# Start-up constant loading split and moved behind the first layer norms, and second-pair projections spread over four PSUM banks

A Trainium2 kernel in raw Bass, reviewed for correctness before it was run.

## The reference

~~~python
import numpy as np
import jax
import jax.numpy as jnp
def _softmax(x, axis=-1):
    return jax.nn.softmax(x, axis=axis)
def _gelu(x):
    return jax.nn.gelu(x, approximate=True)
def _silu(x):
    return jax.nn.silu(x)
def _sigmoid(x):
    return jax.nn.sigmoid(x)
def _layernorm(x, axis=-1, eps=1e-05):
    m = jnp.mean(x, axis=axis, keepdims=True)
    v = jnp.var(x, axis=axis, keepdims=True)
    return (x - m) / jnp.sqrt(v + eps)
def _scatter_add(tgt, idx, src, axis=0):
    return tgt.at[idx].add(src)
def _segment_sum(src, seg, n):
    return jax.ops.segment_sum(src, seg, n)
kernel_name = 'mk_recurrent_d1_jaxref_r8_4167d1'
def setup_inputs(seed: int=0):
    np.random.seed(seed)
    _w = jnp.asarray
    def _L0_attn_setup():
        import jax, jax.numpy as jnp
        import numpy as np
        L, H, D, DH, DF = (4, 16, 128, 64, 512)
        B, S = (4, 128)
        def layer_norm(x, g, b):
            mu = jnp.mean(x, axis=-1, keepdims=True)
            var = jnp.mean((x - mu) ** 2, axis=-1, keepdims=True)
            return (x - mu) * jax.lax.rsqrt(var + 1e-05) * g + b
        def pos_encoding(seq_len, d):
            pos = jnp.arange(seq_len - 1, -1, -1, dtype=jnp.float32)
            freq = 1.0 / 10000.0 ** (jnp.arange(0, d, 2, dtype=jnp.float32) / d)
            ang = pos[:, None] * freq[None, :]
            return jnp.concatenate([jnp.sin(ang), jnp.cos(ang)], axis=-1)
        key = jax.random.key(seed)
        ks = jax.random.split(key, 16)
        s = 0.02
        return {'x': jax.random.normal(ks[0], (B, S, D), jnp.float32), 'W_qkv': jax.random.normal(ks[1], (L, D, 3 * H * DH), jnp.float32) * s, 'W_r': jax.random.normal(ks[2], (L, D, H * DH), jnp.float32) * s, 'W_o': jax.random.normal(ks[3], (L, H * DH, D), jnp.float32) * s, 'u': jax.random.normal(ks[4], (H, DH), jnp.float32) * s, 'v': jax.random.normal(ks[5], (H, DH), jnp.float32) * s, 'ln1_g': jnp.ones((L, D), jnp.float32), 'ln1_b': jnp.zeros((L, D), jnp.float32), 'W_ff1': jax.random.normal(ks[6], (L, D, DF), jnp.float32) * s, 'b_ff1': jnp.zeros((L, DF), jnp.float32), 'W_ff2': jax.random.normal(ks[7], (L, DF, D), jnp.float32) * s, 'b_ff2': jnp.zeros((L, D), jnp.float32), 'ln2_g': jnp.ones((L, D), jnp.float32), 'ln2_b': jnp.zeros((L, D), jnp.float32)}
    _L0_attn_in = _L0_attn_setup()
    def _L0_ffn_setup():
        import jax, jax.numpy as jnp
        import numpy as np
        K = 2
        key = jax.random.key(seed)
        ks = jax.random.split(key, 6)
        B, S, D, U, E = (2, 256, 128, 512, 8)
        return {'x': jax.random.normal(ks[0], (B, S, D), dtype=jnp.float32), 'w_router': jax.random.normal(ks[1], (E, D), dtype=jnp.float32), 'w_up': jax.random.normal(ks[2], (E, U, D), dtype=jnp.float32), 'b_up': jax.random.normal(ks[3], (E, U), dtype=jnp.float32), 'w_down': jax.random.normal(ks[4], (E, D, U), dtype=jnp.float32), 'b_down': jax.random.normal(ks[5], (E, D), dtype=jnp.float32)}
    _L0_ffn_in = _L0_ffn_setup()
    _d = {'L0_attn_x': _L0_attn_in['x'], 'L0_attn_W_qkv': _L0_attn_in['W_qkv'], 'L0_attn_W_r': _L0_attn_in['W_r'], 'L0_attn_W_o': _L0_attn_in['W_o'], 'L0_attn_u': _L0_attn_in['u'], 'L0_attn_v': _L0_attn_in['v'], 'L0_attn_ln1_g': _L0_attn_in['ln1_g'], 'L0_attn_ln1_b': _L0_attn_in['ln1_b'], 'L0_attn_W_ff1': _L0_attn_in['W_ff1'], 'L0_attn_b_ff1': _L0_attn_in['b_ff1'], 'L0_attn_W_ff2': _L0_attn_in['W_ff2'], 'L0_attn_b_ff2': _L0_attn_in['b_ff2'], 'L0_attn_ln2_g': _L0_attn_in['ln2_g'], 'L0_attn_ln2_b': _L0_attn_in['ln2_b'], 'L0_ffn_w_router': _L0_ffn_in['w_router'], 'L0_ffn_w_up': _L0_ffn_in['w_up'], 'L0_ffn_b_up': _L0_ffn_in['b_up'], 'L0_ffn_w_down': _L0_ffn_in['w_down'], 'L0_ffn_b_down': _L0_ffn_in['b_down']}
    _x0 = _d['L0_attn_x']
    _d['L0_attn_x'] = jax.random.normal(jax.random.fold_in(jax.random.key(seed), 1), (2, 1024, 128), dtype=_x0.dtype)
    del _x0
    return _d
def reference(L0_attn_x, L0_attn_W_qkv, L0_attn_W_r, L0_attn_W_o, L0_attn_u, L0_attn_v, L0_attn_ln1_g, L0_attn_ln1_b, L0_attn_W_ff1, L0_attn_b_ff1, L0_attn_W_ff2, L0_attn_b_ff2, L0_attn_ln2_g, L0_attn_ln2_b, L0_ffn_w_router, L0_ffn_w_up, L0_ffn_b_up, L0_ffn_w_down, L0_ffn_b_down):
    def _L0_attn_ref(x, W_qkv, W_r, W_o, u, v, ln1_g, ln1_b, W_ff1, b_ff1, W_ff2, b_ff2, ln2_g, ln2_b):
        import jax, jax.numpy as jnp
        import numpy as np
        L, H, D, DH, DF = (4, 16, 128, 64, 512)
        B, S = (4, 128)
        def layer_norm(x, g, b):
            mu = jnp.mean(x, axis=-1, keepdims=True)
            var = jnp.mean((x - mu) ** 2, axis=-1, keepdims=True)
            return (x - mu) * jax.lax.rsqrt(var + 1e-05) * g + b
        def pos_encoding(seq_len, d):
            pos = jnp.arange(seq_len - 1, -1, -1, dtype=jnp.float32)
            freq = 1.0 / 10000.0 ** (jnp.arange(0, d, 2, dtype=jnp.float32) / d)
            ang = pos[:, None] * freq[None, :]
            return jnp.concatenate([jnp.sin(ang), jnp.cos(ang)], axis=-1)
        b, s_len, _ = x.shape
        r = pos_encoding(s_len, D)
        h = x
        inv_sqrt_d = 1.0 / jnp.sqrt(jnp.float32(DH))
        for i in range(L):
            qkv = h @ W_qkv[i]
            q, k, val = jnp.split(qkv, 3, axis=-1)
            q = q.reshape(b, s_len, H, DH)
            k = k.reshape(b, s_len, H, DH)
            val = val.reshape(b, s_len, H, DH)
            kr = (r @ W_r[i]).reshape(s_len, H, DH)
            AC = jnp.einsum('bqhd,bkhd->bhqk', q + u, k)
            BD = jnp.einsum('bqhd,khd->bhqk', q + v, kr)
            prob = jax.nn.softmax((AC + BD) * inv_sqrt_d, axis=-1)
            vec = jnp.einsum('bhqk,bkhd->bqhd', prob, val).reshape(b, s_len, H * DH)
            h = layer_norm(h + vec @ W_o[i], ln1_g[i], ln1_b[i])
            ff = jax.nn.relu(h @ W_ff1[i] + b_ff1[i]) @ W_ff2[i] + b_ff2[i]
            h = layer_norm(ff, ln2_g[i], ln2_b[i])
        return h
    def _L0_ffn_ref(x, w_router, w_up, b_up, w_down, b_down):
        import jax, jax.numpy as jnp
        import numpy as np
        K = 2
        logits = jnp.einsum('bsd,ed->bse', x, w_router)
        top_logits, idx = jax.lax.top_k(logits, K)
        router_weights = jax.nn.softmax(top_logits, axis=-1)
        h = jnp.einsum('eud,bsd->bseu', w_up, x) + b_up[None, None]
        h = jax.nn.gelu(h, approximate=False)
        y = jnp.einsum('edu,bseu->bsed', w_down, h) + b_down[None, None]
        y_k = jnp.take_along_axis(y, idx[..., None], axis=2)
        out = jnp.einsum('bskd,bsk->bsd', y_k, router_weights)
        return out
    x = L0_attn_x
    xn = _layernorm(x, axis=-1)
    s = _L0_attn_ref(xn, L0_attn_W_qkv, L0_attn_W_r, L0_attn_W_o, L0_attn_u, L0_attn_v, L0_attn_ln1_g, L0_attn_ln1_b, L0_attn_W_ff1, L0_attn_b_ff1, L0_attn_W_ff2, L0_attn_b_ff2, L0_attn_ln2_g, L0_attn_ln2_b)
    g = _silu(_L0_ffn_ref(xn, L0_ffn_w_router, L0_ffn_w_up, L0_ffn_b_up, L0_ffn_w_down, L0_ffn_b_down))
    x = x + s * g
    return x
_drawn_inputs = setup_inputs
def setup_inputs(seed=0):
    import zlib
    import numpy as np
    out = dict(_drawn_inputs(seed))
    spreads = {'L0_attn_ln1_g': (1.0, 0.2),
     'L0_attn_ln1_b': (0.0, 0.1),
     'L0_attn_b_ff1': (0.0, 0.1),
     'L0_attn_b_ff2': (0.0, 0.1),
     'L0_attn_ln2_g': (1.0, 0.2),
     'L0_attn_ln2_b': (0.0, 0.1)}
    factors = {'L0_attn_W_r': 177.495, 'L0_attn_u': 200.0, 'L0_attn_v': 188.149, 'L0_ffn_b_down': 8.0}
    for name, (base, spread) in spreads.items():
        noise = np.random.default_rng([zlib.crc32(name.encode()), seed]).standard_normal(out[name].shape)
        drawn = base * np.exp(spread * noise) if base else spread * noise
        out[name] = jnp.asarray(drawn.astype(out[name].dtype))
    for name, factor in factors.items():
        out[name] = (out[name] * factor).astype(out[name].dtype)
    return out
~~~

## The kernel before

This version passed the check below.

Parts that the change does not touch are left out, as marked.

~~~python
from contextlib import ExitStack
import concourse.bass as bass
from concourse import mybir
LAYERS, BATCH, SEQ, D, HEADS, DH, FF = 4, 2, 1024, 128, 16, 64, 512
EXPERTS, UP = 8, 512
PAIRS = HEADS // 2
KT = SEQ // 128
HALF = 512
TOK = BATCH * SEQ
MX_TILES = 32
PROJ = [("k", 0), ("k", 1), ("q", 0), ("q", 1)]
PROJ_AT = {6: 0, 8: 1, 11: 2, 13: 3}
MX_AT = ["", "", "", "bc", "abc", "abc", "ab", "abc", "ab", "abc", "abc", "ab", "abc", "ab", "abc", "a"]
FIRST_MX_AT = ["abc", "abc", "ab", "", "", "abc", "abc", "abc", "abc", "abc", "abc", "abc", "abc", "abc", "abc", "ab"]
BEFORE = 24
POOL_BOTH = (4, 5, 9, 11, 12, 14)
DONE = 8 * (HEADS - 2)
RC_AT = 7
SPLIT_AT = 4
EXP0 = 64
TAIL_AT = 1
SUM_AT = 9
def build(nc, a, out_t):
    f32 = mybir.dt.float32
    f32r = mybir.dt.float32r
    ALU = mybir.AluOpType
    ACT = mybir.ActivationFunctionType
    AX = mybir.AxisListType.X
    SCALE = DH ** -0.5
    EPS = 1e-5
    ctx = ExitStack()
    with ctx:
        def sb(name, shape, dt=f32):
            return ctx.enter_context(nc.sbuf_tensor(name, shape, dt))
        def sem(name):
            return ctx.enter_context(nc.semaphore(name))
        xn_dram = nc.dram_tensor("xn_scratch", [BATCH + 1, D, SEQ], f32).ap()
        g_dram = nc.dram_tensor("gate_scratch", [BATCH, D, SEQ], f32).ap()
        route_dram = nc.dram_tensor("route_scratch", [EXPERTS, TOK], f32).ap()
        v_dram = nc.dram_tensor("v_scratch", [KT, 128, HEADS * DH], f32).ap()
        c_dram = nc.dram_tensor("c_scratch", [HEADS, 2, SEQ], f32).ap()
        rowsum_dram = nc.dram_tensor("rowsum_scratch", [PAIRS, 2, SEQ], f32).ap()
# ... lines 43 to 119 left out
        cmp_b = gate_b[0][:, 1024:2048].rearrange("p (t e j) -> p t e j", t=16, e=EXPERTS)
        sel_last_raw = gate_b[1][0:4, 1024:1152]
        sel_raw = gate_b[1][0:2 * HEADS, 0:1024]
        bank = [ctx.enter_context(nc.psum_tensor(f"bank{i}", [128, HALF], f32)) for i in range(4)]
        mxp = ctx.enter_context(nc.psum_tensor("mxp", [128, 2, HALF], f32))
        pv = ctx.enter_context(nc.psum_tensor("pv", [128, HALF], f32))
        pj = ctx.enter_context(nc.psum_tensor("pj", [128, HALF], f32))
        acc_bank = [pv, pj]
        first_bank = [pj, pv, bank[2], bank[3]]
        consts = sem("consts_loaded")
        ready0 = sem("constants_ready")
        seeded = sem("semaphores_seeded")
        x_in = sem("x_loaded")
        ln_t, ln_var, ln_rs, ln_y, ln_b, ln_out = (sem(s) for s in (
            "ln_transposed", "ln_variance", "ln_rstd", "ln_normalised", "ln_back", "ln_out"))
        dve_chain, act_chain = sem("dve_chain"), sem("act_chain")
        xn_out = sem("xn_stored")
        lg_done, route_ln, route_ex, route_g, route_tr, route_cp, route_out = (sem(s) for s in (
            "logits", "route_sub", "route_exp", "route_gates", "route_transposed", "route_copied", "route_stored"))
# ... lines 139 to 168 left out
        SEEDS = [(exp_done, EXP0 + 4), (pv_done, 2), (add_done[0], 2), (add_done[1], 2), (sum_cp, 1), (pv_ev, 1),
                 (sum_mm, 3), (sum_out, 1), (k2_rows, 1), (qm_rows, 1), (score_tiles, 1), (mx_mm, 1), (mx_red, 2),
                 (st_done, 1), (op_done, 1), (f2_mm, 1),
                 (proj, 1), (w_split, 1), (m_row[0], 1), (m_row[1], 1),
                 (mo_acc, 8), (gelu_done, 4), (down_done, 2), (fin_done, 2), (res_out, 16)]
        block = ctx.enter_context(nc.Block())
        @block.sync
        def _(sp):
            for s, k in SEEDS:
                sp.sem_inc(s, k)
            sp.sem_inc(seeded, 1)
            sp.dma_start(xT, a["xT"][:, 0:SEQ]).then_inc(x_in, 16)
            sp.dma_start(ident[:, :], a["ident"]).then_inc(consts, 16)
            sp.dma_start(w_rt[:, :], a["w_routerT"]).then_inc(consts, 16)
            sp.dma_start(tie[:, :, :], a["tie"]).then_inc(consts, 16)
            sp.dma_start(st_rT, a["rT"]).then_inc(consts, 16)
            sp.dma_start(sel_raw, a["sel"]).then_inc(consts, 16)
            sp.dma_start(sel_last_raw, a["sel_last"]).then_inc(consts, 16)
            sp.wait_ge(ln_t, 2)
            sp.dma_start(xT, a["xT"][:, SEQ:TOK]).then_inc(x_in, 16)
            for b in range(BATCH):
                sp.wait_ge(ln_out, 2 * (b + 1))
                sp.dma_start(xn_dram[b], xn[:, b * SEQ:(b + 1) * SEQ]).then_inc(xn_out, 16)
            def expert_weights(s, e):
                sp.dma_start(e_up[s], a["w_upT"][e]).then_inc(e_in[s], 16)
                sp.dma_start(e_dn[s], a["w_downT"][e].rearrange("(c p) d -> p c d", p=128)).then_inc(e_in[s], 16)
                sp.dma_start(bias_e[:, s, :], a["bias_e"][e]).then_inc(e_in[s], 16)
            def load_c_weights(l, wk, u, wr, v):
# ... lines 197 to 199 left out
                sp.dma_start(v, a["v"].broadcast_to([128, SEQ])).then_inc(cw_in, 16)
            sp.dma_start(xn_dram[BATCH], xn[:, 0:SEQ]).then_inc(xn_out, 16)
            for e in range(2):
                expert_weights(e, e)
# ... lines 204 to 206 left out
            sp.wait_ge(route_out, 16)
            sp.wait_ge(ready0, 3)
            for e in range(2):
                sp.dma_start(gate_b[e], route_dram[e:e + 1, :].broadcast_to([128, TOK])).then_inc(gate_in[e], 16)
            with sp.Fori(1, EXPERTS // 2) as ep:
                for s in range(2):
# ... lines 213 to 215 left out
                    sp.dma_start(gate_b[s], route_dram[bass.ds(e, 1), :].broadcast_to([128, TOK])).then_inc(gate_in[s], 16)
            sp.wait_ge(xn_out, 16 * BATCH + 16)
            sp.wait_ge(xn_split, 1)
            sp.wait_ge(lg_done, 1)
            sp.dma_start(hT[:, :], xn_dram[0]).then_inc(h_in, 16)
            def load_w(m, l, p):
                sp.wait_ge(w_split, m + 1)
# ... lines 223 to 226 left out
            def raw(x):
                return x.bitcast(f32)
            def k2_tile(m, s, c_rows=None):
                sp.wait_ge(lo_done, 4 * m + 2)
                for h in range(2):
                    sp.dma_start(raw(k2[0:64, s, h, :]), raw(kq_hi[64 * h:64 * h + 64, 0, :])).then_inc(k2_rows, 16)
                    if c_rows:
                        c_rows(h)
            def qm_tile(m):
                sp.wait_ge(lo_done, 4 * m + 4)
                sp.wait_ge(mx_mm, 32 * m + 1)
                for h in range(2):
# ... lines 239 to 289 left out
            with sp.Fori(0, BATCH) as b:
                with sp.Fori(0, LAYERS) as l:
# ... lines 292 to 294 left out
                    sp.wait_ge(seeded, 1)
                    sp.dma_start(st_rT, a["rT"]).then_inc(layer_in, 16)
                    load_w(g * PAIRS + 1, l, 1)
                    sp.dma_start(st_wv, a["W_qkv"][l, :, 2 * SEQ:3 * SEQ]).then_inc(layer_in, 16)
# ... lines 299 to 316 left out
                    sp.wait_ge(c_out, 32 * g + 32)
                    sp.wait_ge(g_out, 16 * BATCH)
                    sp.wait_ge(res_out, 16 * b + 16)
                    m_rows(g * PAIRS, 0, 0)
# ... lines 321 to 323 left out
                    k2_tile(g * PAIRS + 1, 1, c_from_dram(1, 1))
                    sp.wait_ge(lo_done, 4 * (g * PAIRS + 1) + 4)
                    rest_tiles(1)
                    load_w(g * PAIRS + 2, l, 2)
# ... lines 328 to 353 left out
                sp.wait_ge(seeded, 1)
                sp.dma_start(st_x, a["xT"].rearrange("d (b n) -> d b n", b=BATCH)[:, b, :]).then_inc(fin_in, 16)
                sp.dma_start(st_wv, g_dram[b]).then_inc(fin_in, 16)
                sp.wait_ge(fin_done, 2 * b + 3)
                sp.wait_ge(seeded, 1)
                sp.dma_start(hT[:, :], xn_dram[b + 1]).then_inc(h_in, 16)
                sp.wait_ge(fin_done, 2 * b + 4)
                sp.wait_ge(seeded, 1)
                sp.dma_start(out_t.rearrange("d (b n) -> d b n", b=BATCH)[:, b, :], st_out).then_inc(res_out, 16)
            sp.wait_ge(res_out, BATCH * 16 + 16)
            sp.wait_ge(h_in, BATCH * 16 + 16)
        @block.tensor
        def _(pe):
            def ln(H, half):
                for i in range(4):
                    t = half * 4 + i
                    last = nc.tensor.transpose(mxp[:, half, i * 128:(i + 1) * 128], xT[:, t * 128:(t + 1) * 128], ident[:, :])
                last.then_inc(ln_t, 1)
            def ln_back(H, half):
                pe.wait_ge(ln_y, H + 1)
                for i in range(4):
                    last = nc.tensor.transpose(mxp[:, half, i * 128:(i + 1) * 128], yT[:, half * 4 + i, :], ident[:, :])
                last.then_inc(ln_b, 1)
            pe.wait_ge(seeded, 1)
            pe.wait_ge(consts, 96)
            for b in range(BATCH):
                pe.wait_ge(x_in, 16 * (b + 1))
                for half in range(2):
                    if b:
                        pe.wait_ge(ln_out, half + 1)
                    ln(2 * b + half, half)
                for half in range(2):
                    ln_back(2 * b + half, half)
            pe.wait_ge(ln_out, 4)
            for t in range(16):
                last = nc.tensor.matmul(mxp[:, 0, t * EXPERTS:(t + 1) * EXPERTS], xn[:, t * 128:(t + 1) * 128],
                                        w_rt[:, :], start=True, stop=True)
            last.then_inc(lg_done, 1)
            pe.wait_ge(route_g, 1)
            for t in range(16):
                last = nc.tensor.transpose(bank[t // 4][0:EXPERTS, (t % 4) * 128:(t % 4 + 1) * 128], lg[:, t, :], ident[:, :])
                if t % 4 == 3:
                    last.then_inc(route_tr, 1)
            pe.wait_ge(route_cp, 4)
            pe.wait_ge(xn_split, 1)
            with pe.Fori(0, EXPERTS // 2) as ep:
# ... lines 400 to 424 left out
                for u in range(8):
                    if u < 7:
                        up(u + 1)
                    down(u)
            def project(m, i, after=(), dst=pj):
                kind, c = PROJ[i]
                if i in after:
                    pe.wait_ge(lo_done, 4 * m + i)
                cols = slice(c * HALF, (c + 1) * HALF)
                w = 1 if kind == "k" else 0
# ... lines 435 to 464 left out
            def unit(g, p, s, prev=True, proj2=True, nxt=True):
# ... lines 466 to 468 left out
                for step in range(16):
# ... lines 470 to 501 left out
                    if prev and step == TAIL_AT:
                        if nxt:
                            pe.wait_ge(lo_done, 4 * n + 8)
                        pe.wait_ge(sum_cp, 2 * n)
                        sums(n - 1, 1)
                    if step == SUM_AT:
                        if proj2:
                            pe.wait_ge(lo_done, 4 * n + 10)
                        pe.wait_ge(sum_cp, 2 * n + 1)
                        sums(n, 0)
            with pe.Fori(0, BATCH) as b:
                with pe.Fori(0, LAYERS) as l:
                    g = b * LAYERS + l
                    n0 = g * PAIRS
                    pe.wait_ge(ln_out, 4 * g + 4)
                    pe.wait_ge(w_split, n0 + 2)
                    for i in range(4):
                        if i < 2:
# ... lines 520 to 531 left out
                    for i in range(16):
                        if i >= 4:
                            pe.wait_ge(v_ev, 16 * g + i - 3)
                        b_i = (i + 2) % 4
                        if i in (2, 3):
                            pe.wait_ge(c_lo_done, 2 * g + i - 1)
                        if i in (0, 1):
                            pe.wait_ge(lo_done, 4 * n0 + i + 3)
                        ks, cs = slice((i // 2) * 128, (i // 2 + 1) * 128), slice((i % 2) * HALF, (i % 2 + 1) * HALF)
                        nc.tensor.matmul(bank[b_i][:, :], h_hi[:, ks], wv_hi[:, cs], start=True, stop=False)
                        nc.tensor.matmul(bank[b_i][:, :], h_hi[:, ks], wv_lo[:, cs], start=False, stop=False)
                        nc.tensor.matmul(bank[b_i][:, :], h_lo[:, ks], wv_hi[:, cs], start=False, stop=True).then_inc(v_mm, 1)
                        if i >= 8:
                            for _ in range(2):
                                max_tile(n0, 0, t)
                                t += 1
                    pe.wait_ge(w_split, n0 + 3)
                    for i in range(4):
                        pe.wait_ge(lo_done, 4 * (n0 + 1) + max(i - 1, 0))
                        project(n0 + 1, i, dst=acc_bank[1 - i % 2])
                        for _ in range(2):
                            max_tile(n0, 0, t)
                            t += 1
                    pe.wait_ge(v_ev, 16 * g + 16)
                    pe.wait_ge(lo_done, 4 * (n0 + 1) + 4)
                    scores(n0, 0, 0)
                    scores(n0, 0, 1)
                    with pe.Fori(0, 1) as p:
                        unit(g, p, 0, prev=False)
                    with pe.Fori(0, 2) as j:
                        unit(g, j * 2 + 1, 1)
                        unit(g, j * 2 + 2, 0)
                    with pe.Fori(5, 6) as p:
# ... lines 565 to 567 left out
                    with pe.Fori(7, 8) as p:
                        unit(g, p, 1, proj2=False, nxt=False)
                    pe.wait_ge(sum_cp, 2 * (n0 + 7) + 2)
                    sums(n0 + 7, 1)
                    pe.wait_ge(rrow_in, 32 * g + 32)
                    pe.wait_ge(exp_done, EXP0 + 32 * (n0 + PAIRS) + 4)
                    for i in range(2 * PAIRS + 3):
                        if i < 2 * PAIRS:
# ... lines 576 to 586 left out
                        if i == 3:
                            pe.wait_ge(weights_in, 64 * g + 64)
                            pe.wait_ge(sum_cp, 2 * (n0 + PAIRS) + 1)
                            pe.wait_ge(pv_ev, 2 * (n0 + PAIRS) + 1)
                        if i >= 3:
                            o = i - 3
# ... lines 593 to 598 left out
                    H = 4 * g + 4
# ... lines 600 to 602 left out
                    def ff1(half):
                        pe.wait_ge(ln_out, H + half + 1)
                        for f in range(4):
                            if half:
                                pe.wait_ge(f1_act, 8 * g + f + 1)
                            nc.tensor.matmul(bank[f][:, :], w_f1[:, f * 128:(f + 1) * 128],
                                             hT[:, half * HALF:(half + 1) * HALF], start=True, stop=True).then_inc(f1_mm, 1)
                    def ff2(half):
                        pe.wait_ge(f1_act, 8 * g + 4 * half + 4)
                        hs = slice(half * HALF, (half + 1) * HALF)
                        for f in range(4):
                            last = nc.tensor.matmul(acc_bank[half][:, :], w_f2[:, f, :], hid[:, f, hs], start=(f == 0), stop=(f == 3))
                        last.then_inc(f2_mm, 1)
                    ln_back(H, 0)
# ... lines 617 to 620 left out
                    pe.wait_ge(x2_done, 2 * g + 1)
                    ln(H + 2, 0)
                    ff2(1)
                    ln_back(H + 2, 0)
                    pe.wait_ge(x2_done, 2 * g + 2)
                    ln(H + 3, 1)
                    ln_back(H + 3, 1)
        @block.scalar
        def _(act):
            def ln(H, half, out, scale=1.0, bias=0.0):
                act.wait_ge(ln_var, H + 1)
                nc.scalar.activation(rs_l[:, :], var4[:, :], ACT.Ln).then_inc(act_chain, 1)
                act.wait_ge(act_chain, H + 1)
                nc.scalar.activation(rs_y[:, :], rs_l[:, :], ACT.Exp, scale=-0.5).then_inc(ln_rs, 1)
            def ln_finish(H, half, out, scale=1.0, bias=0.0):
                act.wait_ge(ln_b, H + 1)
                nc.scalar.activation(out, mxp[:, half, :], ACT.Identity, scale=scale, bias=bias).then_inc(ln_out, 1)
            act.wait_ge(seeded, 1)
            nc.scalar.preload_act_table_set("natural_log_exp_and_others")
            act.wait_ge(consts, 96)
            nc.scalar.activation(r_hi[:, :], st_rT, ACT.Copy).then_inc(ready0, 1)
            for b in range(BATCH):
                for half in range(2):
                    ln(2 * b + half, half, None)
                for half in range(2):
                    ln_finish(2 * b + half, half, xn[:, b * SEQ + half * HALF:b * SEQ + (half + 1) * HALF])
            act.wait_ge(route_ln, 1)
            nc.scalar.activation(rt1[:, :, :], rt1[:, :, :], ACT.Exp).then_inc(route_ex, 1)
            for i in range(4):
                act.wait_ge(route_tr, i + 1)
                nc.scalar.activation(route_t[:, i * HALF:(i + 1) * HALF], bank[i][0:EXPERTS, :], ACT.Copy).then_inc(route_cp, 1)
            with act.Fori(0, EXPERTS // 2) as ep:
                for s in range(2):
                    e = ep * 2 + s
                    act.wait_ge(e_in[s], ep * 48 + 48)
                    for tc in range(4):
                        act.wait_ge(down_done, e * 4 + tc + 1)
                        for f in range(5):
                            if f < 4:
                                act.wait_ge(up_done, (e * 4 + tc) * 4 + f + 1)
                                nc.scalar.activation(e_h[tc % 2][:, f, :], bank[f][:, :], ACT.Gelu,
                                                     bias=bias_e[:, s, f:f + 1]).then_inc(gelu_done, 1)
                            if f > 0:
                                act.wait_ge(gelu_done, (e * 4 + tc) * 4 + f + 4)
                                nc.scalar.activation(e_hid[tc % 2][0][:, f - 1, :], e_h[tc % 2][:, f - 1, :], ACT.Copy)\
                                    .then_inc(ghi_done, 1)
            act.wait_ge(mo_acc, 4 * EXPERTS + 8)
            nc.scalar.activation(gate_b[0], gacc, ACT.Sigmoid).then_inc(sig, 1)
            def hi_half(m, i, src=pj):
                kq, c = i // 2, i % 2
                if i == 0:
# ... lines 672 to 674 left out
                act.wait_ge(proj, 4 * m + i + 2)
                nc.scalar.activation(kq_hi[:, kq, c * HALF:(c + 1) * HALF], src[:, :], ACT.Copy).then_inc(hi_done, 1)
            def unit(g, p, prev=True, proj2=True):
                n = g * PAIRS + p
                for step in range(16):
                    act.wait_ge(pv_done, 16 * n + step + 1)
                    for h in range(2):
                        act.wait_ge(add_done[h], 16 * n + step + 1)
                        i = 2 * step + h
                        act.wait_ge(st_done, 32 * n + i + 2)
                        nc.scalar.activation(probs[:, i % 4, :], bank[i % 4][:, :], ACT.Exp, scale=SCALE).then_inc(exp_done, 1)
                    if prev and step == 0:
                        evacuate(n - 1, p - 1, 1)
# ... lines 688 to 695 left out
            def evacuate(n, p, half):
                act.wait_ge(pv_done, 16 * n + 8 * half + 10)
                nc.scalar.activation(big[:, bass.ds(p * SEQ + half * HALF, HALF)], pv[:, :], ACT.Copy).then_inc(pv_ev, 1)
            def sum_copy(n, half):
                act.wait_ge(sum_mm, 2 * n + half + 4)
                if half == 0:
                    act.wait_ge(sum_out, 32 * n + 1)
                nc.scalar.activation(srow[:, half * HALF:(half + 1) * HALF], pj[:, :], ACT.Copy).then_inc(sum_cp, 1)
            nc.scalar.preload_act_table_set("natural_log_exp_and_others")
            act.wait_ge(gfin, 1)
            for b in range(BATCH):
                act.dma_start(g_dram[b], gacc[:, b * SEQ:(b + 1) * SEQ]).then_inc(g_out, 16)
            with act.Fori(0, BATCH) as b:
                with act.Fori(0, LAYERS) as l:
# ... lines 710 to 713 left out
                    for half in range(2):
                        hs = slice(half * HALF, (half + 1) * HALF)
                        nc.scalar.activation(h_hi[:, hs], hT[:, hs], ACT.Copy).then_inc(hh_done, 1)
                    for i in range(4):
                        hi_half(n0, i, first_bank[i])
                    for half in range(2):
                        act.wait_ge(c_mm, 2 * g + half + 1)
                        nc.scalar.activation(c_hl[:, 0, half * HALF:(half + 1) * HALF], bank[half][0:HEADS, :], ACT.Copy)\
                            .then_inc(c_hi_done, 1)
                    for i in range(16):
                        t, c = i // 2, i % 2
                        act.wait_ge(v_mm, 16 * g + i + 1)
                        if t >= 4 and c == 0:
                            act.wait_ge(v_out[t % 4], 32 * g + 16)
                        nc.scalar.activation(st_val[t % 4][:, c * HALF:(c + 1) * HALF], bank[(i + 2) % 4][:, :],
                                             ACT.Copy).then_inc(v_ev, 1)
                        if c:
                            act.wait_ge(v_ev, 16 * g + i + 1)
                            act.dma_start(v_dram[t], st_val[t % 4]).then_inc(v_out[t % 4], 16)
                    for i in range(4):
                        hi_half(n0 + 1, i, acc_bank[1 - i % 2])
                    with act.Fori(0, 1) as p:
                        unit(g, p, prev=False)
                    with act.Fori(0, 4) as j:
                        unit(g, j + 1)
                    with act.Fori(5, 6) as p:
                        unit(g, p)
                    with act.Fori(6, 7) as p:
                        unit(g, p, proj2=False)
                    with act.Fori(7, 8) as p:
                        unit(g, p, proj2=False)
                    evacuate(n0 + 7, 7, 1)
                    sum_copy(n0 + 7, 1)
                    H = 4 * g + 4
                    act.wait_ge(weights_in, 64 * g + 64)
                    for half in range(2):
                        ln(H + half, half, None)
                    def relu(half):
                        hs = slice(half * HALF, (half + 1) * HALF)
                        for f in range(4):
                            act.wait_ge(f1_mm, 8 * g + 4 * half + f + 1)
                            nc.scalar.activation(hid[:, f, hs], bank[f][:, :], ACT.Relu, bias=par[:, 5 + f:6 + f])\
                                .then_inc(f1_act, 1)
                    def ff_out(half):
                        act.wait_ge(f2_mm, 2 * g + half + 2)
                        nc.scalar.activation(xT[:, half * HALF:(half + 1) * HALF], acc_bank[half][:, :], ACT.Identity,
                                             bias=par[:, 4:5]).then_inc(x2_done, 1)
                    ln_finish(H, 0, hT[:, 0:HALF], par[:, 0:1], par[:, 1:2])
                    relu(0)
                    ln_finish(H + 1, 1, hT[:, HALF:SEQ], par[:, 0:1], par[:, 1:2])
                    ff_out(0)
                    relu(1)
                    ln(H + 2, 0, None)
                    ff_out(1)
                    ln_finish(H + 2, 0, hT[:, 0:HALF], par[:, 2:3], par[:, 3:4])
                    ln(H + 3, 1, None)
                    ln_finish(H + 3, 1, hT[:, HALF:SEQ], par[:, 2:3], par[:, 3:4])
        @block.vector
        def _(dve):
            def ln(H, half, chain):
                def link(ins, k):
                    ins.then_inc(dve_chain, 1)
                    dve.wait_ge(dve_chain, H * 6 + k)
                dve.wait_ge(ln_t, H + 1)
                for i in range(4):
                    last = nc.vector.bn_stats(bst[:, i, :], mxp[:, half, i * 128:(i + 1) * 128])
                link(last, 1)
                nc.vector.memset(rs_t[:, 2, :], 0.0)
                for i in range(4):
                    last = nc.vector.bn_aggr(mv[:, i, :], bst[:, i, :])
                link(last, 2)
                nc.vector.tensor_scalar(var4[:, :], mv[:, :, 1], EPS, None, ALU.add).then_inc(ln_var, 1)
                dve.wait_ge(ln_var, H + 1)
                dve.wait_ge(ln_rs, H + 1)
# ... lines 788 to 791 left out
                for i in range(4):
                    last = nc.vector.tensor_scalar(yT[:, half * 4 + i, :], mxp[:, half, i * 128:(i + 1) * 128],
                                                   mv[:, i, 0:1], rstd[:, i:i + 1], ALU.subtract, ALU.mult)
                last.then_inc(ln_y, 1)
            dve.wait_ge(seeded, 1)
            nc.vector.memset(ones[:, :], 1.0)
            nc.vector.memset(rrow[:, :].bitcast(f32), 0.0)
            nc.vector.memset(qm[64:128, :, :].bitcast(f32), 1.0)
            nc.vector.memset(zeros[:, :], 0.0).then_inc(ready0, 1)
            dve.wait_ge(consts, 96)
            nc.vector.tensor_copy(sel[:, :, :].rearrange("p a n -> p (a n)"), sel_raw)
            nc.vector.tensor_copy(sel_last[:, :], sel_last_raw)
            dve.wait_ge(ready0, 2)
            nc.vector.tensor_tensor(r_lo[:, :], st_rT, r_hi[:, :].bitcast(f32), ALU.subtract).then_inc(ready0, 1)
            for b in range(BATCH):
                for half in range(2):
                    ln(2 * b + half, half, None)
            dve.wait_ge(ready0, 3)
            dve.wait_ge(lg_done, 1)
            rch = [0]
            def rlink(ins):
                rch[0] += 1
                ins.then_inc(wc_chain, 1)
                dve.wait_ge(wc_chain, rch[0])
            rlink(nc.vector.tensor_copy(lg[:, :, :].rearrange("p t e -> p (t e)"), mxp[:, 0, 0:16 * EXPERTS]))
            l_j = lg[:, :, :].unsqueeze(2).broadcast_to([128, 16, EXPERTS, EXPERTS])
            l_e = lg[:, :, :].unsqueeze(3).broadcast_to([128, 16, EXPERTS, EXPERTS])
# ... lines 819 to 823 left out
            rlink(nc.vector.tensor_reduce(rt2[:, :, :], cmp_a, AX, ALU.add))
            rlink(nc.vector.tensor_scalar(rt2[:, :, :], rt2[:, :, :], 2.0, None, ALU.is_lt))
            nc.vector.tensor_tensor(rt1[:, :, :], lg[:, :, :], rt3[:, :].unsqueeze(2).broadcast_to([128, 16, EXPERTS]),
                                    ALU.subtract).then_inc(route_ln, 1)
            dve.wait_ge(route_ex, 1)
            rlink(nc.vector.tensor_tensor(rt2[:, :, :], rt2[:, :, :], rt1[:, :, :], ALU.mult))
# ... lines 830 to 843 left out
            RC = WC0 + 2
            def gelu_lo(s, u, tc):
                for f in range(4):
                    dve.wait_ge(ghi_done, u * 4 + f + 1)
                    nc.vector.tensor_tensor(e_hid[tc % 2][1][:, f, :], e_h[tc % 2][:, f, :],
                                            e_hid[tc % 2][0][:, f, :].bitcast(f32), ALU.subtract).then_inc(glo_done, 1)
            def add_expert(s, u, tc):
                ts = slice(tc * HALF, (tc + 1) * HALF)
# ... lines 852 to 875 left out
            def reciprocals(g, part, rows):
# ... lines 877 to 880 left out
                dve.wait_ge(rc_chain, 4 * g + 2 * part + 2)
                nc.vector.tensor_tensor(rc_lo[rows, :], rcp[rows, :], rc_hi[rows, :].bitcast(f32), ALU.subtract).then_inc(rc_done, 1)
            def lo_half(m, i, src=pj):
                kq, c = i // 2, i % 2
                cs = slice(c * HALF, (c + 1) * HALF)
                dve.wait_ge(hi_done, 4 * m + i + 1)
                nc.vector.tensor_tensor(kq_lo[:, kq, cs], src[:, :], kq_hi[:, kq, cs].bitcast(f32), ALU.subtract)\
                    .then_inc(lo_done, 1)
            def max_reduce(m, t):
                half, h, j, c = t // 16, t // 8 % 2, t // 2 % 4, t % 2
                dve.wait_ge(mx_mm, 32 * m + t + 2)
                nc.vector.reduce_max(mx[:, half, h, j, c:c + 1], mxp[:, c, :], AX).then_inc(mx_red, 1)
                if t % 16 == 15:
                    dve.wait_ge(mx_red, 32 * m + t + 3)
                    nc.vector.tensor_tensor(mx_all[:, half, :, :], mx[:, half, :, :, 0], mx[:, half, :, :, 1],
                                            ALU.max).then_inc(m_chain, 1)
                    dve.wait_ge(m_chain, 4 * m + 2 * half + 1)
                    dve.wait_ge(m_row[half], 64 * m + 1)
                    nc.vector.tensor_scalar(m_hl[:, half, :, 0, :], mx_all[:, half, :, :], -1.0, None, ALU.mult).then_inc(m_chain, 1)
                    dve.wait_ge(m_chain, 4 * m + 2 * half + 2)
                    nc.vector.scalar_tensor_tensor(m_hl[:, half, :, 1, :], mx_all[:, half, :, :], -1.0,
                                                   m_hl[:, half, :, 0, :].bitcast(f32), op0=ALU.mult,
                                                   op1=ALU.subtract).then_inc(m_split, 1)
            def unit(g, p, prev=True, proj2=True, nxt=True):
                n = g * PAIRS + p
# ... lines 906 to 927 left out
            with dve.Fori(0, BATCH) as b:
                with dve.Fori(0, LAYERS) as l:
                    g = b * LAYERS + l
                    n0 = g * PAIRS
                    for half in range(2):
                        hs = slice(half * HALF, (half + 1) * HALF)
                        dve.wait_ge(hh_done, 2 * g + half + 1)
                        nc.vector.tensor_tensor(h_lo[:, hs], hT[:, hs], h_hi[:, hs].bitcast(f32), ALU.subtract).then_inc(hl_done, 1)
                    for i in range(4):
                        lo_half(n0, i, first_bank[i])
                    for half in range(2):
                        dve.wait_ge(c_hi_done, 2 * g + half + 1)
                        hs = slice(half * HALF, (half + 1) * HALF)
                        nc.vector.tensor_tensor(c_hl[:, 1, hs], bank[half][0:HEADS, :], c_hl[:, 0, hs].bitcast(f32), ALU.subtract)\
                            .then_inc(c_lo_done, 1)
                    for t in range(16):
                        max_reduce(n0, t)
                    for i in range(4):
                        lo_half(n0 + 1, i, acc_bank[1 - i % 2])
                        for t in range(16 + 2 * i, 18 + 2 * i):
                            max_reduce(n0, t)
                    with dve.Fori(0, 1) as p:
                        unit(g, p, prev=False)
                    with dve.Fori(1, 6) as p:
                        unit(g, p)
                    with dve.Fori(6, 7) as p:
                        unit(g, p, proj2=False)
                    with dve.Fori(7, 8) as p:
                        unit(g, p, proj2=False, nxt=False)
                    for i in range(2 * PAIRS):
# ... lines 958 to 960 left out
                        if i == 2 * PAIRS - 2:
                            dve.wait_ge(pv_ev, 2 * (n0 + PAIRS) + 1)
                        v = vecT[:, i // 2, (i % 2) * HALF:(i % 2 + 1) * HALF]
                        dve.wait_ge(bc_mm, 2 * PAIRS * g + i + 1)
                        nc.vector.tensor_tensor(v, bank[i % 4][:, :], v, ALU.mult).then_inc(vec_norm, 1)
                    for half in range(2):
                        hs = slice(half * HALF, (half + 1) * HALF)
                        dve.wait_ge(op_done, 2 * g + half + 2)
                        nc.vector.tensor_tensor(xT[:, hs], acc_bank[half][:, :], hT[:, hs], ALU.add).then_inc(x1_done, 1)
                    for k in range(2):
                        for half in range(2):
                            ln(4 * g + 4 + 2 * k + half, half, None)
                        if k == 0:
                            c_weights(g + 1, RC + 4 * EXPERTS + 2 * g, st_wk, st_u, st_wr, st_v)
                dve.wait_ge(ln_out, 4 * b * LAYERS + 4 * LAYERS + 4)
                dve.wait_ge(fin_in, b * 32 + 32)
                nc.vector.tensor_tensor(st_out, hT[:, :], st_wv, ALU.mult).then_inc(fin_done, 1)
                dve.wait_ge(fin_done, 2 * b + 3)
                nc.vector.tensor_tensor(st_out, st_out, st_x, ALU.add).then_inc(fin_done, 1)
        @block.gpsimd
        def _(pool):
            pool.wait_ge(seeded, 1)
            pool.wait_ge(ready0, 3)
            pool.wait_ge(ln_out, 4)
            for i in range(4):
# ... lines 986 to 988 left out
            pool.wait_ge(xn_chain, 1)
            nc.gpsimd.tensor_tensor(xn_lo, xn, xn_hi.bitcast(f32), ALU.subtract).then_inc(xn_split, 1)
            with pool.Fori(0, EXPERTS // 2) as ep:
                for s in range(2):
# ... lines 993 to 999 left out
                    for i in range(2):
                        pool.wait_ge(ew_chain, e * 2 + i + 1)
                        nc.gpsimd.tensor_tensor(e_w[s][1][:, i * HALF:(i + 1) * HALF], raw_w[i],
                                                e_w[s][0][:, i * HALF:(i + 1) * HALF].bitcast(f32),
                                                ALU.subtract).then_inc(ew_split, 1)
            def split_w(m):
                pool.wait_ge(wraw_in, 32 * m + 32)
# ... lines 1007 to 1031 left out
            with pool.Fori(0, BATCH) as b:
                with pool.Fori(0, LAYERS) as l:
# ... lines 1034 to 1040 left out
                    pool.wait_ge(wv_chain, g + 1)
                    nc.gpsimd.tensor_tensor(wv_lo, st_wv, wv_hi.bitcast(f32), ALU.subtract).then_inc(wv_split, 1)
                    split_w(g * PAIRS + 1)
                    with pool.Fori(0, 3) as j:
# ... lines 1045 to 1055 left out
def kernel(**inputs):
# ... lines 1057 to 1066 left out
    sel_last = np.tile(np.repeat(np.eye(2, dtype=np.float32), 64, axis=1), (2, 1))
# ... lines 1068 to 1091 left out
    args = {k: nc.dram_tensor("in_" + k, v.shape, _mybir.dt.from_np(v.dtype), kind="ExternalInput").ap()
            for k, v in arrays.items()}
    out = nc.dram_tensor("out_T", (D, TOK), _mybir.dt.float32, kind="ExternalOutput").ap()
# ... lines 1095 to 1098 left out
~~~

## The change

The opening layer norms should start once the identity and `x` have landed, so `ident` gets its own semaphore and the remaining constants are waited for only where they are used. The position table lands in `hT`, idle until attention begins, and is split into `r_hi` and `r_lo` after the norms. In each layer, the second head pair's four projections go to `first_bank` (`pj`, `pv`, `bank[2]`, `bank[3]`) instead of alternating between two banks, so the tensor engine no longer waits for each low half to be drained. Unused arguments of the `ln` helpers are dropped.

~~~diff
--- before.py
+++ after.py
@@ -125,9 +125,9 @@
         pv = ctx.enter_context(nc.psum_tensor("pv", [128, HALF], f32))
         pj = ctx.enter_context(nc.psum_tensor("pj", [128, HALF], f32))
         acc_bank = [pv, pj]
         first_bank = [pj, pv, bank[2], bank[3]]
-        consts = sem("consts_loaded")
+        consts, ident_in = sem("consts_loaded"), sem("identity_loaded")
         ready0 = sem("constants_ready")
         seeded = sem("semaphores_seeded")
         x_in = sem("x_loaded")
         ln_t, ln_var, ln_rs, ln_y, ln_b, ln_out = (sem(s) for s in (
@@ -177,12 +177,12 @@
             for s, k in SEEDS:
                 sp.sem_inc(s, k)
             sp.sem_inc(seeded, 1)
             sp.dma_start(xT, a["xT"][:, 0:SEQ]).then_inc(x_in, 16)
-            sp.dma_start(ident[:, :], a["ident"]).then_inc(consts, 16)
+            sp.dma_start(ident[:, :], a["ident"]).then_inc(ident_in, 16)
             sp.dma_start(w_rt[:, :], a["w_routerT"]).then_inc(consts, 16)
             sp.dma_start(tie[:, :, :], a["tie"]).then_inc(consts, 16)
-            sp.dma_start(st_rT, a["rT"]).then_inc(consts, 16)
+            sp.dma_start(hT[:, :], a["rT"]).then_inc(consts, 16)
             sp.dma_start(sel_raw, a["sel"]).then_inc(consts, 16)
             sp.dma_start(sel_last_raw, a["sel_last"]).then_inc(consts, 16)
             sp.wait_ge(ln_t, 2)
             sp.dma_start(xT, a["xT"][:, SEQ:TOK]).then_inc(x_in, 16)
@@ -374,9 +374,9 @@
                 for i in range(4):
                     last = nc.tensor.transpose(mxp[:, half, i * 128:(i + 1) * 128], yT[:, half * 4 + i, :], ident[:, :])
                 last.then_inc(ln_b, 1)
             pe.wait_ge(seeded, 1)
-            pe.wait_ge(consts, 96)
+            pe.wait_ge(ident_in, 16)
             for b in range(BATCH):
                 pe.wait_ge(x_in, 16 * (b + 1))
                 for half in range(2):
                     if b:
@@ -384,8 +384,9 @@
                     ln(2 * b + half, half)
                 for half in range(2):
                     ln_back(2 * b + half, half)
             pe.wait_ge(ln_out, 4)
+            pe.wait_ge(consts, 80)
             for t in range(16):
                 last = nc.tensor.matmul(mxp[:, 0, t * EXPERTS:(t + 1) * EXPERTS], xn[:, t * 128:(t + 1) * 128],
                                         w_rt[:, :], start=True, stop=True)
             last.then_inc(lg_done, 1)
@@ -545,15 +546,16 @@
                             for _ in range(2):
                                 max_tile(n0, 0, t)
                                 t += 1
                     pe.wait_ge(w_split, n0 + 3)
+                    pe.wait_ge(lo_done, 4 * (n0 + 1))
                     for i in range(4):
-                        pe.wait_ge(lo_done, 4 * (n0 + 1) + max(i - 1, 0))
-                        project(n0 + 1, i, dst=acc_bank[1 - i % 2])
+                        if i == 2:
+                            pe.wait_ge(v_ev, 16 * g + 16)
+                        project(n0 + 1, i, dst=first_bank[i])
                         for _ in range(2):
                             max_tile(n0, 0, t)
                             t += 1
-                    pe.wait_ge(v_ev, 16 * g + 16)
                     pe.wait_ge(lo_done, 4 * (n0 + 1) + 4)
                     scores(n0, 0, 0)
                     scores(n0, 0, 1)
                     with pe.Fori(0, 1) as p:
@@ -626,9 +628,9 @@
                     ln(H + 3, 1)
                     ln_back(H + 3, 1)
         @block.scalar
         def _(act):
-            def ln(H, half, out, scale=1.0, bias=0.0):
+            def ln(H):
                 act.wait_ge(ln_var, H + 1)
                 nc.scalar.activation(rs_l[:, :], var4[:, :], ACT.Ln).then_inc(act_chain, 1)
                 act.wait_ge(act_chain, H + 1)
                 nc.scalar.activation(rs_y[:, :], rs_l[:, :], ACT.Exp, scale=-0.5).then_inc(ln_rs, 1)
@@ -636,15 +638,15 @@
                 act.wait_ge(ln_b, H + 1)
                 nc.scalar.activation(out, mxp[:, half, :], ACT.Identity, scale=scale, bias=bias).then_inc(ln_out, 1)
             act.wait_ge(seeded, 1)
             nc.scalar.preload_act_table_set("natural_log_exp_and_others")
-            act.wait_ge(consts, 96)
-            nc.scalar.activation(r_hi[:, :], st_rT, ACT.Copy).then_inc(ready0, 1)
             for b in range(BATCH):
                 for half in range(2):
-                    ln(2 * b + half, half, None)
+                    ln(2 * b + half)
                 for half in range(2):
                     ln_finish(2 * b + half, half, xn[:, b * SEQ + half * HALF:b * SEQ + (half + 1) * HALF])
+            act.wait_ge(consts, 80)
+            nc.scalar.activation(r_hi[:, :], hT[:, :], ACT.Copy).then_inc(ready0, 1)
             act.wait_ge(route_ln, 1)
             nc.scalar.activation(rt1[:, :, :], rt1[:, :, :], ACT.Exp).then_inc(route_ex, 1)
             for i in range(4):
                 act.wait_ge(route_tr, i + 1)
@@ -730,9 +732,9 @@
                         if c:
                             act.wait_ge(v_ev, 16 * g + i + 1)
                             act.dma_start(v_dram[t], st_val[t % 4]).then_inc(v_out[t % 4], 16)
                     for i in range(4):
-                        hi_half(n0 + 1, i, acc_bank[1 - i % 2])
+                        hi_half(n0 + 1, i, first_bank[i])
                     with act.Fori(0, 1) as p:
                         unit(g, p, prev=False)
                     with act.Fori(0, 4) as j:
                         unit(g, j + 1)
@@ -746,9 +748,9 @@
                     sum_copy(n0 + 7, 1)
                     H = 4 * g + 4
                     act.wait_ge(weights_in, 64 * g + 64)
                     for half in range(2):
-                        ln(H + half, half, None)
+                        ln(H + half)
                     def relu(half):
                         hs = slice(half * HALF, (half + 1) * HALF)
                         for f in range(4):
                             act.wait_ge(f1_mm, 8 * g + 4 * half + f + 1)
@@ -762,16 +764,16 @@
                     relu(0)
                     ln_finish(H + 1, 1, hT[:, HALF:SEQ], par[:, 0:1], par[:, 1:2])
                     ff_out(0)
                     relu(1)
-                    ln(H + 2, 0, None)
+                    ln(H + 2)
                     ff_out(1)
                     ln_finish(H + 2, 0, hT[:, 0:HALF], par[:, 2:3], par[:, 3:4])
-                    ln(H + 3, 1, None)
+                    ln(H + 3)
                     ln_finish(H + 3, 1, hT[:, HALF:SEQ], par[:, 2:3], par[:, 3:4])
         @block.vector
         def _(dve):
-            def ln(H, half, chain):
+            def ln(H, half):
                 def link(ins, k):
                     ins.then_inc(dve_chain, 1)
                     dve.wait_ge(dve_chain, H * 6 + k)
                 dve.wait_ge(ln_t, H + 1)
@@ -797,17 +799,16 @@
             nc.vector.memset(ones[:, :], 1.0)
             nc.vector.memset(rrow[:, :].bitcast(f32), 0.0)
             nc.vector.memset(qm[64:128, :, :].bitcast(f32), 1.0)
             nc.vector.memset(zeros[:, :], 0.0).then_inc(ready0, 1)
-            dve.wait_ge(consts, 96)
+            for b in range(BATCH):
+                for half in range(2):
+                    ln(2 * b + half, half)
+            dve.wait_ge(consts, 80)
             nc.vector.tensor_copy(sel[:, :, :].rearrange("p a n -> p (a n)"), sel_raw)
             nc.vector.tensor_copy(sel_last[:, :], sel_last_raw)
             dve.wait_ge(ready0, 2)
-            nc.vector.tensor_tensor(r_lo[:, :], st_rT, r_hi[:, :].bitcast(f32), ALU.subtract).then_inc(ready0, 1)
-            for b in range(BATCH):
-                for half in range(2):
-                    ln(2 * b + half, half, None)
-            dve.wait_ge(ready0, 3)
+            nc.vector.tensor_tensor(r_lo[:, :], hT[:, :], r_hi[:, :].bitcast(f32), ALU.subtract).then_inc(ready0, 1)
             dve.wait_ge(lg_done, 1)
             rch = [0]
             def rlink(ins):
                 rch[0] += 1
@@ -942,9 +943,9 @@
                             .then_inc(c_lo_done, 1)
                     for t in range(16):
                         max_reduce(n0, t)
                     for i in range(4):
-                        lo_half(n0 + 1, i, acc_bank[1 - i % 2])
+                        lo_half(n0 + 1, i, first_bank[i])
                         for t in range(16 + 2 * i, 18 + 2 * i):
                             max_reduce(n0, t)
                     with dve.Fori(0, 1) as p:
                         unit(g, p, prev=False)
@@ -968,9 +969,9 @@
                         dve.wait_ge(op_done, 2 * g + half + 2)
                         nc.vector.tensor_tensor(xT[:, hs], acc_bank[half][:, :], hT[:, hs], ALU.add).then_inc(x1_done, 1)
                     for k in range(2):
                         for half in range(2):
-                            ln(4 * g + 4 + 2 * k + half, half, None)
+                            ln(4 * g + 4 + 2 * k + half, half)
                         if k == 0:
                             c_weights(g + 1, RC + 4 * EXPERTS + 2 * g, st_wk, st_u, st_wr, st_v)
                 dve.wait_ge(ln_out, 4 * b * LAYERS + 4 * LAYERS + 4)
                 dve.wait_ge(fin_in, b * 32 + 32)
~~~

## The check

The check is the build for the chip, then a run in the instruction-level simulator with its race detector on. The run must end, and the outputs must be finite and agree with the reference within bounds. The ways it can end:

A. it passes
B. a data race: two accesses to the same memory (SBUF, PSUM or DRAM) that nothing orders, a PSUM bank conflict among them
C. a semaphore race: a wait that different increments can meet, or an increment or clear that is not ordered with a wait and can change what the wait sees
D. deadlock or hang: instructions wait on each other for ever, whether the build finds the cycle, the simulator stops, or the run times out
E. NaN or inf turns up in an output or on the way
F. wrong values: finite, but they differ from the reference by more than the check allows
G. a read of memory that was never written or still holds another tile's data, or an access out of bounds
H. the build refuses the kernel: no space, an operand or instruction that the hardware rules do not allow, or a check of the builder such as low-precision accumulation
I. the chip stops the program with an error

## The review, before the run

**Constant counts.** Five DMAs still increment `consts`: `w_rt`, `tie`, `rT`, `sel_raw` and `sel_last_raw`. 5 × 16 = 80 matches every new `wait_ge(consts, 80)`. `ident` gives `ident_in` 16, and PE, the only visible reader of `ident`, waits for 16. PE waits for `consts` before the logits matmul reads `w_rt`. DVE waits before `tie` and the selectors. Safe.

**`ready0`.** It is unseeded and takes three increments: the DVE `zeros` memset, the ACT `r_hi` copy and the DVE `r_lo` subtract. DVE's wait for 2 needs its own memset plus `r_hi`, since `r_lo` comes later on the same queue. No other pair can meet it. The removed `dve.wait_ge(ready0, 3)` was a wait on DVE's own result. The visible routing code reads neither `r_lo` nor `sel`.

**Start-up cycle.** ACT reaches `r_hi` after four `ln_finish` calls. Those need PE's `ln_back`, which needs DVE's `ln_y`, and DVE issues all of those before it waits on `ready0`. Pool waits for `ready0` 3 and `ln_out` 4; neither depends on Pool. No cycle.

**`hT` as landing place.** The DMA writes it; ACT and DVE read it after `consts` 80. The next visible writer is `sp.dma_start(hT[:, :], xn_dram[0])`. SP has passed `sp.wait_ge(ready0, 3)` by then, and also `xn_split`, which follows Pool's `ready0` wait. Both reads are therefore ordered before the overwrite. The f32 type and [128, SEQ] shape match the old source.

**Selectors.** `sel_raw` and `sel_last_raw` lie in `gate_b[1]` and now stay live through the norms. The broadcast into `gate_b` sits behind SP's `ready0` 3 wait. The selector copies precede `r_lo` in DVE order, so they are covered.

**Projection banks.** PE, ACT and DVE all use `first_bank[i]`, so producer and readers agree.
- `pj` and `pv` last held pair `n0`. `lo_done >= 4*(n0+1)` means all four of its low halves are finished.
- `bank[2]` and `bank[3]` last held value tiles i = 12 and 13, since `(i+2)%4` gives 2 and 3. Draining them needs `v_ev` 16g+14; the wait at `i == 2` asks for 16g+16.
- That wait also covers value tiles 14 and 15 in banks 0 and 1 before `scores`, so moving it up loses nothing.
- Before scores or PV work can reuse any bank, PE waits for `lo_done` 4(n0+1)+4, after DVE's last read of all four.
- Within a bank, `proj` orders PE before ACT, and `hi_done` orders ACT before DVE. ACT and DVE do not read one bank together.

**Progress and trips.** ACT drains all sixteen value tiles before `hi_half(n0+1, 0)`, so PE's wait at `i == 2` does not depend on later PE work. The max tiles still pair up: 16 in the value loop, then 16 to 23 in four pairs, as on DVE. The thresholds carry `g` and `n0`, so all eight layer trips shift consistently.

**Helpers.** Every visible ACT call is now `ln(H)` and every DVE call `ln(H, half)`. The dropped arguments were unused or `None`.

**Numerics.** The same hi/lo splits are computed; only timing and banks change.

**Least trust.** The buffer views in lines 43 to 119 are left out. If `yT` or `xn` overlapped `hT`, or `yT` overlapped `gate_b[1]`, the norms would overwrite constants not yet consumed. A first-layer `load_c_weights` target inside `hT` would race too. `hT[:, :]` is indexed like a tensor of its own, while views such as `xT`, `xn` and `st_rT` are passed bare, which argues against overlap. The waits before the `hT` load match the readers of `xn`, but they equally suit staging loads into `st_rT` and `st_wv` that follow. This cannot be closed completely from the visible code.

Chances: A 75%, B 11%, C 2%, D 3%, E 1%, F 4%, G 2%, H 1%, I 1%.

Forecast: A

## The result

The version passed the check.

## Which parts matter

Each of these was run through the same check:

- the change without its part at lines 378 to 551 (from `pe.wait_ge(consts, 96)`) of the kernel before: deadlocked ("DeadlockException: Deadlock detected! / simulate(): machine quiescent with 27 timeline(s) still parked — deadlock: /   core 0 I-4426: parked on SemWait { wait: SyncWait { sync_type: semaphore, id: 106, ant_name: Some("ln_variance"), wait_mode: sem_ge_imm, wait_value: Some(1), wait_reg: None }, receive_overhead_ns: 8 }")

## Why

**The constant semaphores.** After the change `ident` increments `ident_in`. Five visible DMAs remain on `consts`, so it can reach 5 × 16 = 80. PE waits `pe.wait_ge(ident_in, 16)`, and all three engines ask `consts` for 80. Only the full sum is waited for, so the order in which the five transfers land does not matter.

The run with a part left out decides this place. That part covers the PE edits from `pe.wait_ge(consts, 96)` through the second pair's `project` call, so PE kept that wait.
- On PE the wait stands before the first `ln`, whose last transpose increments `ln_t`.
- On DVE, `dve.wait_ge(ln_t, H + 1)` stands before the increment of `ln_var`.
- On ACT, `act.wait_ge(ln_var, H + 1)` is the first wait of its `ln`. With H = 0 it asks for 1, the value in the tool text.

ACT therefore waits for DVE, DVE for PE, and PE for 16 increments that no transfer sends any longer. SP cannot help, because its next wait is `sp.wait_ge(ln_t, 2)`. DVE's own wait for `ln_var` 1 lies beyond its `ln_t` wait, so the parked instruction is ACT's.

**Later use of the constants.** `r_hi` and `r_lo` are now made after the norms. DVE's `dve.wait_ge(ready0, 2)` needs its own memset and ACT's copy. ACT gets there through `ln_finish`, which depends on DVE work issued before that wait, so no cycle forms. Waiting for `ready0` before the four norms on DVE, with ACT's copy after them, would have closed a cycle (not run).

**`hT` and `gate_b[1]`.** The attention load into `hT` and the broadcasts into `gate_b` stand behind `sp.wait_ge(ready0, 3)`. The third increment comes from the `r_lo` subtract, which follows the selector copies on DVE and ACT's read of `hT`. For the `hT` load SP has also passed `sp.wait_ge(xn_split, 1)`, which follows Pool's own wait for `ready0` 3, so that order does not rest on SP's `ready0` wait alone.

**The four projection banks.** PE, ACT and DVE now all index `first_bank[i]`. `pj` and `pv` are free after `pe.wait_ge(lo_done, 4 * (n0 + 1))`. `bank[2]` and `bank[3]` last held value tiles 12 and 13, by `b_i = (i + 2) % 4`. PE's last wait in the value loop, at i = 15, asks for `v_ev` 16g + 12, while tile 13 is drained only at 16g + 14.

The new wait for 16g + 16 at `i == 2` closes that gap. It also covers banks 0 and 1 before `scores`. Without it no visible PE wait would name the copies of tiles 12 and 13. DVE reduces max tiles 16 and 17 after `lo_half(n0 + 1, 0, …)`, which follows those copies through `hi_done`, so a wait inside `max_tile`, in lines left out, might order them as well (not run). ACT issues all sixteen value copies before `hi_half(n0 + 1, 0, …)`, so the wait cannot depend on the projections behind it.

`pe.wait_ge(lo_done, 4 * (n0 + 1) + 4)` still stands before `scores`, so DVE has read all four banks before they are reused.

**What stays open.** The part left out also held PE's switch to `first_bank`, but the machine stopped in the opening norms. A mismatch between PE's old banks and the readers' new ones was therefore never tested. The buffer layout is in lines left out. The pass shows that no overlap did harm in the checked run; it does not show what the layout is. No run shows that the change saves time.

## On a chip

The pass leaves open behaviour under a chip's own timing. The PSUM page of the Trainium skill says that two engines on one bank and quadrant at once raise an error and can corrupt data, reads included; the visible semaphores separate the new bank users, but no chip run is shown. The numerical accuracy of the split matmuls on a chip is also not shown.

## The review in hindsight

The forecast of A was right. The step that decided it was the count "5 × 16 = 80 matches every new `wait_ge(consts, 80)`", taken together with the separate 16 on `ident_in`. The run with PE's old target of 96 deadlocked, which confirms that this count carries the start-up.

The second useful step was to name the last value tiles in `bank[2]` and `bank[3]` and compare 16g + 14 with the wait for 16g + 16. No run tests that step alone, but the visible lines support it.

The place given the least trust was the buffer views in lines left out. The passing race check found no harmful overlap there, and the review rightly said the visible code could not close it. No real flaw shows in the argument.

## What to carry to other kernels

When one transfer moves to its own semaphore, recount the old semaphore and change every engine's target together. One engine left at 96 with only 80 arriving stopped the whole kernel, and the tool named a different wait two steps downstream. Follow such a report back through the engines to the first wait whose target exceeds the increments that can arrive.
